# A change to a kernel

A Trainium2 kernel in Tile. Each change is traced through the code before it is run; then its result is given, and at the end why.

## The inputs

From the reference program:

~~~python
kernel_name = 'mk_conv_preact_d4_conv_nhwc96_7db3f0'
~~~

The reference program's inputs, by name, type and shape:

~~~text
x: float32 [8, 48, 48, 96]
L0_conv_in_proj_w: float32 [384, 96]
L0_conv_conv_w: float32 [192, 1, 3, 3]
L0_conv_conv_b: float32 [192]
L0_conv_x_proj_weight: float32 [4, 38, 192]
L0_conv_dt_projs_weight: float32 [4, 192, 6]
L0_conv_dt_projs_bias: float32 [4, 192]
L0_conv_A_logs: float32 [768, 16]
L0_conv_Ds: float32 [768]
L0_conv_out_norm_w: float32 [192]
L0_conv_out_norm_b: float32 [192]
L0_conv_out_proj_w: float32 [96, 192]
L1_conv_W1: float32 [384, 96]
L1_conv_b1: float32 [384]
L1_conv_W2: float32 [96, 384]
L1_conv_b2: float32 [96]
L1_conv_coef: float32 [384, 3]
L2_conv_in_w: float32 [4, 96, 384]
L2_conv_conv_w: float32 [4, 192, 4]
L2_conv_conv_b: float32 [4, 192]
L2_conv_xproj_w: float32 [4, 192, 38]
L2_conv_dt_w: float32 [4, 6, 192]
L2_conv_dt_b: float32 [4, 192]
L2_conv_A_log: float32 [4, 192, 16]
L2_conv_Dp: float32 [4, 192]
L2_conv_outp_w: float32 [4, 192, 96]
L2_conv_out_w: float32 [384, 96]
L2_conv_out_b: float32 [96]
L3_conv_in_proj_w: float32 [384, 96]
L3_conv_conv_w: float32 [192, 1, 3, 3]
L3_conv_conv_b: float32 [192]
L3_conv_x_proj_w: float32 [4, 38, 192]
L3_conv_dt_projs_w: float32 [4, 192, 6]
L3_conv_dt_projs_b: float32 [4, 192]
L3_conv_A_logs: float32 [768, 16]
L3_conv_Ds: float32 [768]
L3_conv_ln_g: float32 [192]
L3_conv_ln_b: float32 [192]
L3_conv_out_proj_w: float32 [96, 192]
~~~

## The kernel

This version passes the check below. Parts that the changes do not touch are left out, as marked.

~~~python
from contextlib import ExitStack
import numpy as np
import concourse.bass as bass
import concourse.tile as tile
from concourse import mybir
from concourse._compat import with_exitstack
F32 = mybir.dt.float32
AF = mybir.ActivationFunctionType
ALU = mybir.AluOpType
PSUM = bass.MemoryType.PSUM
DRAM = bass.MemoryType.DRAM
H, W, C = 48, 48, 96
L = H * W
DH = 96
NS = 16
NK = 4
R = 6
NBC = 2 * NS + R
P = 128
SEG = 48
BLKS = [(0, 10), (10, 10), (20, 10), (30, 10), (40, 8)]
BMAX = 480
WMAX = BMAX + 1
NG = 8
ORDER = [(0, sg) for sg in range(4)] + [(1, sg) for sg in range(3, -1, -1)]
LOAD_BC = (2, 3, 6, 7)
LOAD_DD = (3, 4)
NBUF = 6
UP = 96
UG = 73
UR = 7
NM = 3
FAR = 1e30
CH = 96
ON_POOL = {1: 1, 3: 2, 5: 1, 7: 2}
DIRS_SS = [(False, False), (True, False), (False, True), (True, True)]
DIRS_L2 = [(False, False), (False, True), (True, False), (True, True)]
def seq(t, col):
    if len(t.shape) == 2:
        return t.rearrange("p (h w) -> p w h" if col else "p (h w) -> p h w", w=W)
    return t.rearrange("p a (h w) -> p a w h" if col else "p a (h w) -> p a h w", w=W)
def rows(t, n):
    return t[:, :n].rearrange("p (r s) -> p r s", s=SEG)
class Block:
    def __init__(self, job, k, blk, first, last, rev):
        self.job, self.k, self.blk, self.first, self.last, self.rev = job, k, blk, first, last, rev
        self.r0, self.nr = BLKS[blk]
        self.n = self.nr * SEG
    def columns(self, restart):
        self.m = self.n + (0 if restart else 1)
        self.col = None if restart else self.n if self.rev else 0
        at = 0 if restart or self.rev else 1
        self.at = slice(at, at + self.n)
@with_exitstack
def vss_stack_kernel(ctx: ExitStack, tc: tile.TileContext, i: dict, out: bass.AP):
# ... lines 56 to 58 left out
    const = ctx.enter_context(tc.tile_pool(name="const", bufs=1))
    dram = ctx.enter_context(tc.tile_pool(name="dram", bufs=1, space=DRAM))
    small = ctx.enter_context(tc.tile_pool(name="small", bufs=1))
    def images(name):
        return [dram.tile([C, L], F32, tag=f"{name}{b}", name=f"{name}{b}") for b in range(nb)]
    x1, x2, x3 = images("x1"), images("x2"), images("x3")
    def weights(pool, names):
        w = {}
        for name in names:
            shape = list(i[name].shape)
            w[name] = pool.tile(shape, F32, tag=f"w_{name}", name=f"w_{name}")
            nc.sync.dma_start(w[name], i[name])
        return w
    wc = weights(const, ("gmat", "ident", "red"))
    eps5 = const.tile([P, 1], F32, tag="eps5", name="eps5")
    nc.gpsimd.memset(eps5, 1e-5)
    ones = const.tile([DH, 1], F32, tag="ones", name="ones")
    nc.gpsimd.memset(ones, 1.0 / (2 * DH))
    mean = const.tile([DH, DH], F32, tag="mean", name="mean")
    nc.gpsimd.memset(mean, 1.0 / (2 * DH))
    def negexp(a):
        nc.scalar.activation(a, a, AF.Exp)
        nc.scalar.mul(a, a, -1.0)
    def broadcast(pool, name):
        n = i[name].shape[1]
        t = pool.tile([DH, n], F32, tag=f"w_{name}", name=f"w_{name}")
        nc.sync.dma_start(t, i[name].to_broadcast([DH, n]))
        return t
    def group_norm(x, into, psum, behind=lambda step: step()):
        got = {}
        yield from norm_scale(x, got, psum, behind)
        for r0, nr in BLKS:
            nc.scalar.activation(into(r0, nr), x[:, r0:r0 + nr, :], AF.Identity, bias=got["shift"], scale=got["rs"])
            yield
    def norm_scale(x, got, psum, behind=lambda step: step()):
        def mean_of(v):
            def run():
                got["p"] = psum()
                nc.tensor.matmul(got["p"][:C, :1], lhsT=wc["gmat"], rhs=v, start=True, stop=True)
            behind(run)
        st = small.tile([C, 6, nc.vector.BN_STATS_DIM], F32, tag="st", name="st")
        for n in range(6):
            nc.vector.bn_stats(st[:, n, :], x[:, 8 * n:8 * n + 8, :])
            if n % 2:
                yield
        mv = small.tile([C, 2], F32, tag="mv", name="mv")
        nc.vector.bn_aggr(mv, st)
        yield
        mean_of(mv[:, 0:1])
        yield
        gm = small.tile([C, 1], F32, tag="gm", name="gm")
        nc.vector.tensor_copy(gm, got["p"][:C, :1])
        dev = small.tile([C, 1], F32, tag="dev", name="dev")
        nc.vector.tensor_sub(dev, mv[:, 0:1], gm)
        nc.vector.tensor_mul(dev, dev, dev)
        nc.vector.tensor_add(dev, dev, mv[:, 1:2])
        for _ in range(7):
            yield
        mean_of(dev)
        yield
        rs = small.tile([C, 1], F32, tag="rs", name="rs", bufs=2)
        nc.scalar.activation(rs, got["p"][:C, :1], AF.Sqrt, bias=eps5[:C])
        yield
        nc.vector.reciprocal(rs, rs)
        shift = small.tile([C, 1], F32, tag="shift", name="shift", bufs=2)
        nc.vector.scalar_tensor_tensor(shift, gm, -1.0, rs, ALU.mult, ALU.mult)
        got["rs"], got["shift"] = rs, shift
        yield
    def scans(dirs, restart, a, pools, ps, stage1, opening, done, side, tail):
# ... lines 128 to 134 left out
        carry = pools["carry"].tile([P, 24], F32, tag="carry", name="carry")
        zero = pools["carry"].tile([P, 6], F32, tag="zero", name="zero")
# ... lines 137 to 140 left out
        def load_dd(b, half):
            t = pools["dd"].tile([P, 3 * 2 * WMAX], F32, tag="dd", name="dd")
            nc.sync.dma_start(t[:, :6 * b.m], b.dd[half].unsqueeze(1).to_broadcast([32, 4, 6 * b.m]))
            b.got[half] = t[:, :6 * b.m].rearrange("p (g t m) -> p g t m", g=3, t=2)
        def load_bc(t):
            b, slot = blocks[t // NG], t % NG
            sg = ORDER[slot][1]
            other = t - slot + NG - 1 - slot
            n = min(free, key=lambda n: free[n])
            free[n] = other
            r = pools["bc"].tile([P, 2 * BMAX], F32, tag=f"bc{n}", name=f"bc{n}")
            rows4 = b.bcd[8 * sg:8 * sg + 8, :].rearrange("(s w) n -> s (w n)", w=2)
            nc.sync.dma_start(r[:, :2 * b.n], rows4.unsqueeze(0).to_broadcast([32, 4, 2 * b.n]))
            bcs[t] = bcs[other] = r[:, :2 * b.n].rearrange("p (w n) -> p w n", w=2)
        def copy_b(t):
            if t >= NG * len(blocks):
                return
            b, slot = blocks[t // NG], t % NG
            if slot == NG // 2:
                bps[t] = bps[t - 1]
                return
            bps[t] = ps("b", 1)
            nc.scalar.copy(bps[t][:, :b.n], bcs[t][:, 0, :b.n])
        def units(tile, b, lo, hi):
            return tile[:, lo * b.m:hi * b.m].rearrange("p (u m) -> p u m", m=b.m)
        def make_dbu(t, engine):
# ... lines 167 to 169 left out
            if t // 2 not in dbus:
                dbus[t // 2] = pools["dbu"].tile([P, 6 * WMAX], F32, tag="dbu", name="dbu")
# ... lines 172 to 179 left out
        def bring(t):
            if t >= nt or restart:
                return
            b, q = turns[t]
            o = units(dbus[t], b, 0, 6)[:, :, b.col]
            nc.scalar.copy(o, zero if b.first else carry[:, 6 * q:6 * q + 6])
        def make_da(t, pair):
            if t >= nt:
                return
            b, q = turns[t]
            da = ps("da", 2, 1024)
            das[t, pair] = da
            for u in (2 * pair, 2 * pair + 1):
                half, sg = ORDER[2 * q + u // 3]
                ci = half * 12 + sg * 3 + u % 3
                at = (u - 2 * pair) * b.m
                nc.scalar.activation(da[:, at:at + b.m], b.got[half][:, u % 3, 0, :], AF.Exp, scale=a[:, b.k, ci:ci + 1])
        def scan(t, pair):
            b, q = turns[t]
            da = das.pop((t, pair))[:, :2 * b.m]
            db = dbus[t][:, 2 * pair * b.m:(2 * pair + 2) * b.m]
            if b.rev:
                da, db = da[:, ::-1], db[:, ::-1]
            nc.vector.tensor_tensor_scan(db, da, db, 0.0, ALU.mult, ALU.add)
        def keep(t, sub):
            b, q = turns[t]
            if b.last or restart:
                return
            last = b.at.start if b.rev else b.at.stop - 1
            nc.scalar.copy(carry[:, 6 * q + 3 * sub:6 * q + 3 * sub + 3], units(dbus[t], b, 3 * sub, 3 * sub + 3)[:, :, last])
        def make_hc(t, sub):
            b, q = turns[t]
            n = b.n
            h = units(dbus[t], b, 3 * sub, 3 * sub + 3)[:, :, b.at]
            nc.gpsimd.tensor_mul(h, h, bcs.pop(2 * t + sub)[:, 1, :n].unsqueeze(1).to_broadcast([P, 3, n]))
        def finish(at):
            while ends:
                b, half = ends.pop()
                for n, step in done(b, half, ys.pop((b, half))):
                    later.setdefault(at + n, []).append(step)
        def reduce(t, sub):
            b, q = turns[t]
            n = b.n
            half, slot = q // 2, 2 * (q % 2) + sub
            if slot == 0:
                ys[b, half] = ps("y", 1)
                lhsT, rhs = opening(b, half)
                nc.tensor.matmul(ys[b, half][:DH, :n], lhsT=lhsT, rhs=rhs, start=True, stop=False)
            y = ys[b, half]
            hc = units(dbus[t], b, 3 * sub, 3 * sub + 3)
            for g in range(3):
                nc.tensor.matmul(y[32 * g:32 * g + 32, :n], lhsT=wc["red"], rhs=hc[:, g, b.at], start=False, stop=(slot == 3))
            if slot == 3:
                ends.append((b, half))
            if sub == 1:
                dbus.pop(t)
        steps = {}
        def plan(b, at):
            b.got = {}
            sources(b, pools)
            for n, step in stage1(b).items():
                steps.setdefault(at + n, []).append(step)
        def run(t):
            for step in steps.pop(t, []):
                step()
        for n, b in enumerate(blocks[:2]):
            plan(b, NG * (n - 2))
        for t in range(-2 * NG, 0):
            run(t)
        for half in range(2):
# ... lines 250 to 252 left out
        for n in range(2):
            copy_b(n)
            make_dbu(n, nc.vector)
            make_dbu(n, nc.gpsimd)
        copy_b(2)
        bring(0)
        make_da(0, 0)
        beside = None
        def aside(at):
            for step in later.pop(at, []):
                step()
            nblk, slot = at // NG + 1, at % NG
            if nblk < len(blocks):
                if slot in LOAD_BC:
                    load_bc(NG * nblk + LOAD_BC.index(slot))
                if slot in LOAD_DD:
                    load_dd(blocks[nblk], LOAD_DD.index(slot))
# ... lines 270 to 316 left out
    def scan_pools(stack):
        def pool(name, bufs, **kw):
            return stack.enter_context(tc.tile_pool(name=name, bufs=bufs, **kw))
        ps = pool("ps", 1, space=PSUM)
        def psum(tag, bufs, n=512):
            return ps.tile([P, n], F32, tag=tag, name=f"ps_{tag}", bufs=bufs)
        pools = {"dd": pool("dd", 3), "bc": pool("bc", 1), "dbu": pool("dbu", 4),
                 "carry": pool("carry", 1), "dds": pool("dds", 1), "bcl": pool("bcl", 1),
                 "dr": pool("dr", 4, space=DRAM)}
        return pools, psum
    def sources(b, pools):
        b.dd = [pools["dr"].tile([32, 6 * b.m], F32, tag=f"dd{half}_{b.n}", name=f"dd{half}") for half in range(2)]
        b.bcd = pools["dr"].tile([2 * NS, b.n], F32, tag=f"bcd_{b.n}", name="bcd")
    def store_dd(b, half):
        nc.sync.dma_start(b.dd[half].rearrange("j (g m) -> g j m", g=3), b.dds[:, half, :2 * b.m])
    def sizes(b, half):
        t = b.dds[:, half]
        return [t[:, n * b.m:(n + 1) * b.m][:, b.at] for n in range(2)]
    def make_du(b, half, u):
        n = b.n
        dt, du = sizes(b, half)
        nc.gpsimd.tensor_mul(rows(du, n), rows(dt, n), u)
        if b.col is None:
            at = SEG - 1 if b.rev else 0
            nc.gpsimd.memset(rows(dt, n)[:, :, at:at + 1], FAR)
        else:
            nc.gpsimd.memset(b.dds[:, half, :2 * b.m].rearrange("p (t m) -> p t m", t=2)[:, :, b.col:b.col + 1], FAR)
    def ss2d(l, xin, xout, b0=0):
        stack = ExitStack()
        pools, ps = scan_pools(stack)
        def pool(name, bufs, **kw):
            return stack.enter_context(tc.tile_pool(name=name, bufs=bufs, **kw))
        wt, big, zp, lnp, xio = pool("wt", 1), pool("big", 3), pool("z", 1), pool("ln", 2), pool("xio", 2)
        zdr = pool("zdr", 3, space=DRAM)
        w = weights(wt, [f"{l}_{n}" for n in ("in", "cb", "xp", "dtb", "a", "d", "nw", "nb", "out")])
        dtw = wt.tile([NBC, NK, 2, DH], F32, tag="dtw", name="dtw")
        nc.sync.dma_start(dtw[2 * NS:], i[f"{l}_dtw"])
        a = w[f"{l}_a"]
        negexp(a)
        dsum = wt.tile([DH, 2], F32, tag="dsum", name="dsum")
        nc.vector.tensor_reduce(dsum, w[f"{l}_d"], mybir.AxisListType.X, ALU.add)
        dskip = wt.tile([DH, 2, DH], F32, tag="dskip", name="dskip")
        for half in range(2):
            nc.scalar.activation(dskip[:, half, :], wc["ident"], AF.Identity, scale=dsum[:, half:half + 1])
        taps = broadcast(wt, f"{l}_cw").rearrange("p (t e) -> p t e", t=9)
        nc.vector.tensor_mul(taps, taps, w[f"{l}_in"][:, :2 * DH].unsqueeze(1).to_broadcast([DH, 9, 2 * DH]))
        wnb = wt.tile([DH, 2, C], F32, tag="wnb", name="wnb")
        for half in range(2):
            nc.scalar.activation(wnb[:, half, :], w[f"{l}_out"][:, half, :], AF.Identity, scale=w[f"{l}_nb"][:, half:half + 1])
        xpad = wt.tile([C, H + 2, W + 2], F32, tag="xpad", name="xpad")
        nc.gpsimd.memset(xpad, 0.0)
        us, yss, zs = {}, {}, {}
        def side_psum():
            return ps("side", 1)
        def front(b):
            x = xpad[:, 1:1 + H, 1:1 + W]
            yield from group_norm(x, lambda r0, nr: xpad[:, 1 + r0:1 + r0 + nr, 1:1 + W], side_psum)
        def load_x(b):
            nc.sync.dma_start(xpad[:, 1:1 + H, 1:1 + W], seq(xin[b], False))
        def conv(b):
            us[b] = big.tile([DH, 2, L], F32, tag="big", name="u")
            zs[b] = zdr.tile([DH, 2, L], F32, tag="z", name="zd")
            for r0, nr in BLKS:
                n = nr * SEG
                for half in range(2):
                    pu = side_psum()
                    for slot in range(7):
                        for tap in ((0,), (1, 2), (3,), (4, 5), (6,), (7, 8), ())[slot]:
                            dy, dx = tap // 3, tap % 3
                            nc.tensor.matmul(pu[:DH, :n], lhsT=taps[:, tap, half * DH:(half + 1) * DH],
                                             rhs=xpad[:, r0 + dy:r0 + dy + nr, dx:dx + W],
                                             start=(tap == 0), stop=(tap == 8))
                        if slot == 6:
                            pz = ps("s1", 1)
                            nc.tensor.matmul(pz[:DH, :n], lhsT=w[f"{l}_in"][:, (2 + half) * DH:(3 + half) * DH],
                                             rhs=xpad[:, 1 + r0:1 + r0 + nr, 1:1 + W], start=True, stop=True)
                        yield
                    s = slice(r0 * W, r0 * W + n)
                    nc.scalar.activation(us[b][:, half, s], pu[:DH, :n], AF.Silu, bias=w[f"{l}_cb"][:, half:half + 1])
                    z = zp.tile([DH, BMAX], F32, tag="z", name="z")
                    nc.scalar.activation(z[:, :n], pz[:DH, :n], AF.Silu)
                    yield
                    nc.sync.dma_start(zs[b][:, half, s], z[:, :n])
        def post(b):
            y = yss[b]
            var = small.tile([CH, L // CH], F32, tag="var", name="var")
            for r0, nr in BLKS:
                n = nr * SEG
                s = slice(r0 * W, r0 * W + n)
                pm = side_psum()
                for half in range(2):
                    nc.tensor.matmul(pm[:DH, :n], lhsT=mean, rhs=y[:, half, s], start=(half == 0), stop=(half == 1))
                yield
                yc = y[:, :, s]
                nc.vector.tensor_sub(yc, yc, pm[:DH, :n].unsqueeze(1).to_broadcast([DH, 2, n]))
                yield
                sq = lnp.tile([DH, 2, BMAX], F32, tag="sq", name="sq", bufs=1)
                nc.scalar.activation(sq[:, :, :n], yc, AF.Square)
                yield
                pv = side_psum()
                for c in range(n // CH):
                    for half in range(2):
                        nc.tensor.matmul(pv[:CH, c:c + 1], lhsT=sq[:, half, c * CH:(c + 1) * CH], rhs=ones,
                                         start=(half == 0), stop=(half == 1))
                yield
                nc.vector.tensor_copy(var[:, r0 * W // CH:(r0 * W + n) // CH], pv[:CH, :n // CH])
                yield
            nc.scalar.activation(var, var, AF.Sqrt, bias=eps5[:CH])
# ... lines 425 to 427 left out
            for r0, nr in BLKS:
                n = nr * SEG
                s = slice(r0 * W, r0 * W + n)
                z = lnp.tile([DH, 2, BMAX], F32, tag="zin", name="zin", bufs=1)
                nc.sync.dma_start(z[:, :, :n], zs[b][:, :, s])
                xi = xio.tile([C, BMAX], F32, tag="xi", name="xi")
# ... lines 434 to 476 left out
        def stage1(b):
            n = b.n
            u = seq(us[b.job], dirs[b.k][0])[:, :, b.r0:b.r0 + b.nr, :]
            got = {}
            def raw(half):
                got["p"] = ps("s1", 1)
                nc.tensor.matmul(got["p"][:DH, :n], lhsT=dtw[2 * NS:, b.k, half, :], rhs=b.bcl[2 * NS:, :n],
                                 start=True, stop=True)
            def biased(half):
                nc.scalar.activation(sizes(b, half)[0], got["p"][:DH, :n], AF.Identity,
                                     bias=w[f"{l}_dtb"][:, b.k, half:half + 1])
            def s0():
                got["p"] = ps("s1", 1)
                for half in range(2):
                    nc.tensor.matmul(got["p"][:NBC, :n], lhsT=w[f"{l}_xp"][:, b.k, half, :], rhs=u[:, half],
                                     start=(half == 0), stop=(half == 1))
            def s1():
                b.bcl = pools["bcl"].tile([NBC, BMAX], F32, tag="bcl", name="bcl")
                nc.scalar.copy(b.bcl[:, :n], got["p"][:NBC, :n])
            def s3():
                nc.sync.dma_start(b.bcd, b.bcl[:2 * NS, :n])
                b.dds = pools["dds"].tile([DH, 2, 2 * WMAX], F32, tag="dds", name="dds")
                biased(0)
            def s5():
                biased(1)
                both = b.dds[:, :, b.at]
                nc.scalar.activation(both, both, AF.Softplus)
            def du(half):
                return lambda: make_du(b, half, u[:, half])
            def store(half):
                return lambda: store_dd(b, half)
            return {0: s0, 1: s1, 2: lambda: raw(0), 3: s3, 4: lambda: raw(1), 5: s5, 6: du(0), 7: du(1),
                    NG + 1: store(0), NG + 2: store(1)}
        def so_far(b, half):
            if b.job not in yss:
                yss[b.job] = big.tile([DH, 2, L], F32, tag="big", name="ysum")
            return seq(yss[b.job][:, half], dirs[b.k][0])[:, b.r0:b.r0 + b.nr, :]
        def opening(b, half):
            if b.k == 0:
                return dskip[:, half, :], us[b.job][:, half, b.r0 * W:b.r0 * W + b.n]
            return wc["ident"], so_far(b, half)
        def done(b, half, y):
            nc.scalar.copy(so_far(b, half), rows(y[:DH], b.n))
            return []
        dirs = DIRS_SS
        load_x(0)
        for _ in front(0):
            pass
        for _ in conv(0):
            pass
        scans(dirs, False, a, pools, ps, stage1, opening, done, side, [])
        for _ in post(nb - 1):
            pass
        stack.close()
    def lines(xin, xout):
        stack = ExitStack()
        pools, ps = scan_pools(stack)
        def pool(name, bufs, **kw):
            return stack.enter_context(tc.tile_pool(name=name, bufs=bufs, **kw))
        wt, xpool, up, gp = pool("wt", 1), pool("x", 2), pool("u", 3), pool("gated", 1)
        w = weights(wt, [f"l2_{n}" for n in ("inz", "cb", "xp", "dtb", "a", "d", "outb")])
        dtw = wt.tile([NBC, NK, 2, DH], F32, tag="dtw", name="dtw")
        nc.sync.dma_start(dtw[2 * NS:], i["l2_dtw"])
        a = w["l2_a"]
        negexp(a)
        taps = broadcast(wt, "l2_cw").rearrange("p (k t e) -> p k t e", k=NK, t=4)
        diag = wt.tile([DH, NK, 2, DH], F32, tag="diag", name="diag")
        wo = wt.tile([DH, NK, 2, C], F32, tag="wo", name="wo")
        wl = {}
        for name in ("l2_outpt", "l2_out", "l2_inu"):
            shape = i[name].shape
            t = pools["dbu"].tile([P, 6 * WMAX], F32, tag="dbu", name="dbu")
            t = t[:shape[0], :int(np.prod(shape[1:]))]
            nc.sync.dma_start(t, i[name].rearrange("p k h c -> p (k h c)" if len(shape) == 4 else "p k c -> p (k c)"))
            wl[name] = t.rearrange("p (k h c) -> p k h c" if len(shape) == 4 else "p (k c) -> p k c",
                                   **dict(zip("kh", shape[1:-1])))
        for k in range(NK):
            nc.vector.tensor_mul(taps[:, k], taps[:, k], wl["l2_inu"][:, k].unsqueeze(1).to_broadcast([DH, 4, 2 * DH]))
            for half in range(2):
                nc.scalar.activation(diag[:, k, half, :], wc["ident"], AF.Identity, scale=w["l2_d"][:, k, half:half + 1])
                p = ps("s1", 2)
                nc.tensor.matmul(p[:DH, :C], lhsT=wl["l2_outpt"][:, k, half, :], rhs=wl["l2_out"][:, k, :],
                                 start=True, stop=True)
                nc.scalar.copy(wo[:, k, half, :], p[:DH, :C])
        pad, step = 3, W + 3
        xpads = []
        for n in range(2):
            t = wt.tile([C, (H + 2 * pad) * step + 2 * pad], F32, tag=f"xpad{n}", name=f"xpad{n}")
            nc.gpsimd.memset(t, 0.0)
            xpads.append(t)
        xs = {}
        def shift(t, dy, dx):
            at = (pad + dy) * step + pad + dx
            return t[:, at:at + H * step].rearrange("p (h w) -> p h w", w=step)[:, :, :W]
        def load_x(b):
            xs[b] = xpool.tile([C, L], F32, tag="x", name="x")
            nc.sync.dma_start(xs[b], xin[b])
        def front(b, behind=lambda step: step()):
            xp = xpads[b % 2]
            yield from group_norm(seq(xs[b], False), lambda r0, nr: shift(xp, 0, 0)[:, r0:r0 + nr, :], lambda: ps("s1", 2),
                                  behind)
        def stage1(b):
            n = b.n
            col, rev = dirs[b.k]
            xp = xpads[b.job % 2]
            got = {}
            def shifted(off):
                v = shift(xp, off, 0).rearrange("p h w -> p w h") if col else shift(xp, 0, off)
                return v[:, b.r0:b.r0 + b.nr, :]
            def conv(half):
                def run():
                    got["u", half] = ps("s1", 2)
                    for tap in range(4):
                        off = tap - 3 if not rev else 3 - tap
                        nc.tensor.matmul(got["u", half][:DH, :n], lhsT=taps[:, b.k, tap, half * DH:(half + 1) * DH],
                                         rhs=shifted(off), start=(tap == 0), stop=(tap == 3))
                return run
            def s2():
                b.ub = up.tile([DH, 2, BMAX], F32, tag="ub", name="ub")
                for half in range(2):
                    nc.scalar.activation(b.ub[:, half, :n], got["u", half][:DH, :n], AF.Silu,
                                         bias=w["l2_cb"][:, b.k, half:half + 1])
            def s3():
                got["p"] = ps("s1", 2)
                for half in range(2):
                    nc.tensor.matmul(got["p"][:NBC, :n], lhsT=w["l2_xp"][:, b.k, half, :], rhs=b.ub[:, half, :n],
                                     start=(half == 0), stop=(half == 1))
            def s4():
                b.bcl = pools["bcl"].tile([NBC, BMAX], F32, tag="bcl", name="bcl")
                nc.scalar.copy(b.bcl[:, :n], got["p"][:NBC, :n])
            def s5():
                s4()
                for half in range(2):
                    got[half] = ps("s1", 2)
                    nc.tensor.matmul(got[half][:DH, :n], lhsT=dtw[2 * NS:, b.k, half, :], rhs=b.bcl[2 * NS:, :n],
                                     start=True, stop=True)
            def s6():
                nc.sync.dma_start(b.bcd, b.bcl[:2 * NS, :n])
                b.dds = pools["dds"].tile([DH, 2, 2 * WMAX], F32, tag="dds", name="dds")
                for half in range(2):
                    nc.scalar.activation(sizes(b, half)[0], got[half][:DH, :n], AF.Softplus,
                                         bias=w["l2_dtb"][:, b.k, half:half + 1])
            def s7():
                for half in range(2):
                    got["z", half] = ps("s1", 2)
                    nc.tensor.matmul(got["z", half][:DH, :n], lhsT=w["l2_inz"][:, b.k, half * DH:(half + 1) * DH],
                                     rhs=shifted(0), start=True, stop=True)
                make_du(b, 0, rows(b.ub[:, 0], n))
            def s8():
                b.zb = up.tile([DH, 2, BMAX], F32, tag="zb", name="zb")
                for half in range(2):
                    nc.scalar.activation(b.zb[:, half, :n], got["z", half][:DH, :n], AF.Silu)
                make_du(b, 1, rows(b.ub[:, 1], n))
            def store(half):
                return lambda: store_dd(b, half)
            return {1: conv(0), 2: conv(1), 3: s2, 4: s3, 5: s5, 6: s6, 7: s7, 8: s8,
                    NG + 1: store(0), NG + 2: store(1)}
        def opening(b, half):
            return diag[:, b.k, half, :], b.ub[:, half, :b.n]
        gated, tail = {}, []
        def done(b, half, y):
            n = b.n
            if half == 0:
                gated[b] = gp.tile([DH, 2, BMAX], F32, tag="gated", name="gated")
# ... lines 641 to 644 left out
            def project():
                got["o"] = ps("s1", 2)
                t = gated.pop(b)
                for h in range(2):
                    nc.tensor.matmul(got["o"][:C, :n], lhsT=wo[:, b.k, h, :], rhs=t[:, h, :n], start=(h == 0), stop=(h == 1))
            def add():
                xv = seq(xs[b.job], dirs[b.k][0])[:, b.r0:b.r0 + b.nr, :]
                v = rows(got["o"][:C], n)
                if b.k == 0:
                    nc.vector.scalar_tensor_tensor(xv, v, w["l2_outb"], xv, ALU.add, ALU.add)
                else:
                    nc.vector.tensor_add(xv, xv, v)
                if b.k == NK - 1 and b.last:
                    nc.sync.dma_start(xout[b.job], xs[b.job])
            return [(2, project), (3, add)]
        def side(job):
            if job + 1 < nb:
                for _ in range(NG):
                    yield
                load_x(job + 1)
                for _ in range(3 * NG + 2):
                    yield
                yield from front(job + 1, tail.append)
        dirs = DIRS_L2
        load_x(0)
        for _ in front(0):
# ... lines 671 to 673 left out
    def spectral(xin, xout):
        stack = ExitStack()
        def pool(name, bufs, **kw):
            return stack.enter_context(tc.tile_pool(name=name, bufs=bufs, **kw))
        wt, xpool, xtp, xhp, upp, zp, row, pp, dr = (
            pool("wt", 1), pool("x", 4), pool("xt", 1), pool("xh", 1), pool("up", 2), pool("z", 1), pool("row", 2),
            pool("ps", 1, space=PSUM), pool("dr", 2, space=DRAM))
        def ps(tag, bufs):
            return pp.tile([P, 512], F32, tag=tag, name=f"ps_{tag}", bufs=bufs)
        w = weights(wt, ("l1_w1", "l1_w1h", "l1_b1", "l1_w2", "l1_b2", "l1_coef", "upt", "downt"))
        coef, w2 = w["l1_coef"], w["l1_w2"]
        w2q = wt.tile([P, NM, C], F32, tag="w2q", name="w2q")
        w2l = wt.tile([P, NM, C], F32, tag="w2l", name="w2l")
        c01 = wt.tile([P, NM], F32, tag="c01", name="c01")
# ... lines 688 to 692 left out
        wlin = wt.tile([C, C], F32, tag="wlin", name="wlin")
        p = ps("a", 2)
        for m in range(NM):
            nc.tensor.matmul(p[:C, :C], lhsT=w["l1_w1h"][:, m, :], rhs=w2l[:, m, :], start=(m == 0), stop=(m == NM - 1))
        nc.scalar.copy(wlin, p[:C, :C])
        p = ps("a", 2)
        for m in range(NM):
            nc.tensor.matmul(p[:C, :1], lhsT=w2[:, m, :], rhs=c01[:, m:m + 1], start=(m == 0), stop=(m == NM - 1))
        bias = wt.tile([C, 1], F32, tag="bias", name="bias")
        nc.vector.tensor_add(bias, p[:C, :1], w["l1_b2"])
        bands = [(h0, min(UR, UG - h0)) for h0 in range(0, UG, UR)]
        xs, xts, norms, ups, ydd, wls = {}, {}, {}, {}, {}, {}
        def load(b):
            if b >= nb:
                return
            xs[b] = xpool.tile([C, L], F32, tag="x", name="x")
            nc.sync.dma_start(xs[b], xin[b])
            xts[b] = xtp.tile([H, C, W], F32, tag="xt", name="xt")
            nc.sync.dma_start(xts[b], xin[b].rearrange("c (h w) -> h c w", w=W))
        def heighten(b):
            if b >= nb:
                return
            xh = xhp.tile([UG, W, C], F32, tag="xh", name="xh")
            xt = xts.pop(b)
            for n, c0 in enumerate(range(0, C, 10)):
                ncs = min(10, C - c0)
                pu = ps("a", 2)
                nc.tensor.matmul(pu[:UG, :ncs * W], lhsT=w["upt"], rhs=xt[:, c0:c0 + ncs, :], start=True, stop=True)
                o = xh[:, :, c0:c0 + ncs].rearrange("p w c -> p c w")
                v = rows(pu[:UG], ncs * W)
                if n % 2:
                    nc.scalar.copy(o, v)
                else:
                    nc.vector.tensor_copy(o, v)
                yield
            d = dr.tile([UG, W, C], F32, tag="upd", name="upd")
            nc.sync.dma_start(d, xh)
            ups[b] = upp.tile([W, UG, C], F32, tag="up", name="up")
            nc.sync.dma_start(ups[b], d.rearrange("h w c -> w h c"))
        def norm(b):
            if b >= nb:
                return
            norms[b] = {}
            yield from norm_scale(seq(xs[b], False), norms[b], lambda: ps("a", 2))
            wl = row.tile([C, C], F32, tag="wl", name="wl")
            nc.scalar.activation(wl, wlin, AF.Identity, scale=norms[b]["rs"])
            p = ps("a", 2)
            nc.tensor.matmul(p[:C, :1], lhsT=wlin, rhs=norms[b]["shift"], start=True, stop=True)
            bl = row.tile([C, 1], F32, tag="bl", name="bl")
            nc.vector.tensor_add(bl, bias, p[:C, :1])
            wls[b] = wl, bl
            yield
        def lower(b):
            if b < 0:
                return
            z = zp.tile([UG, W, C], F32, tag="z", name="z")
            nc.sync.dma_start(z, ydd.pop(b).rearrange("w h c -> h w c"))
            yield
            x, (wl, bl) = xs.pop(b), wls.pop(b)
            for w0 in range(0, W, 10):
                nw = min(10, W - w0)
                xv = seq(x, True)[:, w0:w0 + nw, :]
                po = ps("a", 2)
                nc.tensor.matmul(po[:C, :nw * H], lhsT=wl, rhs=xv, start=True, stop=False)
                for j in range(nw):
                    nc.tensor.matmul(po[:C, j * H:(j + 1) * H], lhsT=z[:, w0 + j, :], rhs=w["downt"],
                                     start=False, stop=(j == nw - 1))
                nc.vector.scalar_tensor_tensor(xv, rows(po[:C], nw * H), bl, xv, ALU.add, ALU.add)
                yield
            nc.sync.dma_start(xout[b], x)
        xus, hqs, yms = {}, {}, {}
        def widen(b, n):
            h0, nh = bands[n]
            px = ps("a", 2)
            for j in range(nh):
                nc.tensor.matmul(px[:C, j * UG:(j + 1) * UG], lhsT=ups[b][:, h0 + j, :], rhs=w["upt"], start=True, stop=True)
            xus[n] = row.tile([C, UR * UG], F32, tag="xu", name="xu")
            nc.vector.tensor_scalar(xus[n][:, :nh * UG], px[:C, :nh * UG], norms[b]["rs"], norms[b]["shift"], ALU.mult, ALU.add)
        def hidden(n):
            m7 = bands[n][1] * UG
            hqs[n] = row.tile([P, NM, UR * UG], F32, tag="hq", name="hq")
            xu = xus.pop(n)
            for m in range(NM):
                ph = ps("h", 3)
                nc.tensor.matmul(ph[:, :m7], lhsT=w["l1_w1"][:, m * P:(m + 1) * P], rhs=xu[:, :m7], start=True, stop=True)
                nc.scalar.activation(hqs[n][:, m, :m7], ph[:, :m7], AF.Square, bias=w["l1_b1"][:, m:m + 1])
        def narrow(n):
            nh = bands[n][1]
            hq = hqs.pop(n)
            yms[n] = row.tile([UG, UR * C], F32, tag="ym", name="ym")
            for part, j0 in enumerate(range(0, nh, 4)):
                j1 = min(nh, j0 + 4)
                py = ps("y", 3)
                for j in range(j0, j1):
                    for m in range(NM):
                        nc.tensor.matmul(py[:UG, (j - j0) * C:(j - j0 + 1) * C], lhsT=hq[:, m, j * UG:(j + 1) * UG],
                                         rhs=w2q[:, m, :], start=(m == 0), stop=(m == NM - 1))
                if part:
                    nc.scalar.copy(yms[n][:, j0 * C:j1 * C], py[:UG, :(j1 - j0) * C])
                else:
                    nc.vector.tensor_copy(yms[n][:, j0 * C:j1 * C], py[:UG, :(j1 - j0) * C])
        def slim(b, n):
            h0, nh = bands[n]
            ym = yms.pop(n)
            yd = row.tile([W, UR * C], F32, tag="yd", name="yd")
            for part, j0 in enumerate(range(0, nh, 4)):
                j1 = min(nh, j0 + 4)
                pd = ps("y", 3)
                nc.tensor.matmul(pd[:W, :(j1 - j0) * C], lhsT=w["downt"], rhs=ym[:, j0 * C:j1 * C], start=True, stop=True)
                if part:
                    nc.scalar.copy(yd[:, j0 * C:j1 * C], pd[:W, :(j1 - j0) * C])
                else:
                    nc.vector.tensor_copy(yd[:, j0 * C:j1 * C], pd[:W, :(j1 - j0) * C])
            nc.sync.dma_start(ydd[b][:, h0:h0 + nh, :], yd[:, :nh * C].rearrange("p (h c) -> p h c", c=C))
        load(0)
        for g in (heighten(0), norm(0)):
            for _ in g:
                pass
        load(1)
        last = len(bands) - 1
        for b in range(nb):
            ydd[b] = dr.tile([W, UG, C], F32, tag="ydd", name="ydd")
            beside = [lower(b - 1), heighten(b + 1)]
            norming = norm(b + 1)
            for n in range(-1, last + 3):
                if n + 1 <= last:
                    widen(b, n + 1)
                if 0 <= n <= last:
                    hidden(n)
                if 1 <= n <= last + 1:
                    narrow(n - 1)
                if n >= 2:
                    slim(b, n - 2)
                if n >= 0:
                    g = beside[n >= 6]
                    for _ in range(2):
                        next(g, None)
                        next(norming, None)
            for g in (*beside, norming):
                for _ in g:
                    pass
            load(b + 2)
        for _ in lower(nb - 1):
            pass
        stack.close()
# ... lines 838 to 841 left out
def _halves(a):
    a = a.reshape(*a.shape[:-1], 2, DH)
    return np.moveaxis(a, -1, 0)
def _per_chunk(a):
    a = a.reshape(NK, 2, 3, 32, 4, 4)
    return a.transpose(3, 5, 0, 1, 4, 2).reshape(P, NK, 24)
def _bc_first(a):
    bc = a[..., R:].reshape(*a.shape[:-1], 2, NS)
    return np.concatenate([np.moveaxis(bc, -2, -1).reshape(*a.shape[:-1], 2 * NS), a[..., :R]], axis=-1)
def _filters():
    n, m = np.arange(UG, dtype=np.float64), np.arange(H, dtype=np.float64)
    lo = UP // 4
    f = np.arange(-lo, lo + 1)
    wave = np.cos(2 * np.pi * (n[:, None] / UG - 2 * m[None, :] / UP)[..., None] * f)
    up = 2.0 / UP * wave.sum(-1)
    edge = np.where(np.abs(f) == lo, 0.5, 1.0)
    down = 1.0 / UG * (wave * edge).sum(-1)
    return np.float32(up.T), np.float32(down)
def _layouts(v):
    x = v["x"]
# ... lines 862 to 865 left out
    ):
        xp, dtw, dtb, nw, nb = (v[p + n] for n in names)
        d[f"{l}_in"] = v[p + "in_proj_w"].T
        d[f"{l}_cw"] = v[p + "conv_w"].reshape(2 * DH, 9).T.reshape(1, -1)
        d[f"{l}_cb"] = _halves(v[p + "conv_b"])
        d[f"{l}_xp"] = _bc_first(xp.reshape(NK, NBC, 2, DH).transpose(3, 0, 2, 1))
        d[f"{l}_dtw"] = dtw.reshape(NK, 2, DH, R).transpose(3, 0, 1, 2)
        d[f"{l}_dtb"] = _halves(dtb)
        d[f"{l}_a"] = _per_chunk(v[p + "A_logs"])
        d[f"{l}_d"] = _halves(v[p + "Ds"].reshape(NK, 2 * DH)).transpose(0, 2, 1)
        d[f"{l}_nw"] = _halves(nw)
        d[f"{l}_nb"] = _halves(nb)
        d[f"{l}_out"] = v[p + "out_proj_w"].reshape(C, 2, DH).transpose(2, 1, 0)
    p = "L2_conv_"
    d["l2_inu"], d["l2_inz"] = np.split(v[p + "in_w"].transpose(1, 0, 2), 2, axis=-1)
    d["l2_cw"] = v[p + "conv_w"].transpose(0, 2, 1).reshape(1, -1)
    d["l2_cb"] = _halves(v[p + "conv_b"])
    d["l2_xp"] = _bc_first(v[p + "xproj_w"].reshape(NK, 2, DH, NBC).transpose(2, 0, 1, 3))
    d["l2_dtw"] = v[p + "dt_w"].reshape(NK, R, 2, DH).transpose(1, 0, 2, 3)
    d["l2_dtb"] = _halves(v[p + "dt_b"])
    d["l2_a"] = _per_chunk(v[p + "A_log"])
    d["l2_d"] = _halves(v[p + "Dp"])
    d["l2_outpt"] = v[p + "outp_w"].reshape(NK, 2, DH, C).transpose(3, 0, 1, 2)
    d["l2_out"] = v[p + "out_w"].reshape(NK, C, C).transpose(1, 0, 2)
    d["l2_outb"] = v[p + "out_b"].reshape(C, 1)
    p = "L1_conv_"
# ... lines 892 to 894 left out
    d["l1_w2"] = v[p + "W2"].T.reshape(NM, P, C).transpose(1, 0, 2)
    d["l1_b2"] = v[p + "b2"].reshape(C, 1)
    d["l1_coef"] = v[p + "coef"].reshape(NM, P, 3).transpose(1, 0, 2)
    d["upt"], d["downt"] = _filters()
    d["ident"] = np.eye(C, dtype=np.float32)
    d["gmat"] = np.kron(np.eye(32), np.full((3, 3), 1 / 3)).astype(np.float32)
    d["red"] = np.repeat(np.eye(32, dtype=np.float32), 4, axis=0)
    return {k: np.ascontiguousarray(a) for k, a in d.items()}
def kernel(**inputs):
    import concourse.bacc as bacc
    from concourse.bass_utils import run_bass_kernel_spmd
    arrays = {f"in_{k}_dram": a for k, a in _layouts({k: np.asarray(a) for k, a in inputs.items()}).items()}
    nc = bacc.Bacc("TRN2", target_bir_lowering=False, num_devices=1)
    ins = {k[3:-5]: nc.dram_tensor(k, a.shape, mybir.dt.from_np(a.dtype), kind="ExternalInput").ap()
           for k, a in arrays.items()}
    nb = arrays["in_x_dram"].shape[0]
    out = nc.dram_tensor("out_0_dram", (nb, C, L), F32, kind="ExternalOutput").ap()
    with tile.TileContext(nc) as tc:
        vss_stack_kernel(tc, ins, out)
    r = run_bass_kernel_spmd(nc, [arrays], core_ids=[0])
    y = r.results[0]["out_0_dram"]
    return np.ascontiguousarray(y.reshape(nb, C, H, W).transpose(0, 2, 3, 1))
~~~

## The check

Each version is built for the chip and then run in the instruction-level simulator with its race detector on. The run must end, and the outputs must be finite and agree with the reference within bounds. A version can fail by a data race, a semaphore race, a deadlock, NaN or inf, wrong values, a read of memory that it has not written, or a refusal by the build. The simulator fills memory that was never written with NaN and refuses most reads of bytes that still belong to an earlier tile. Tile gives a tile its slot at its first write; tiles of one tag take their slots in the order in which the code first writes them, while other ready work may be reordered; a deadlock over slots is found when the kernel is built. The race detector takes semaphore waits and drains, with what follows from them, as order. Queue order serves between TensorE's matmuls and transposes, except in the row-tile case below; on another engine it does not order a compute instruction's write after an earlier compute instruction's read, whatever the distance. It also counts as data races, when nothing orders them, two engines on one PSUM bank and 32-partition quadrant, reads included; two matmuls from different row tiles of one tiling mode into one bank and quadrant; and two Pool instructions in which different Q7 cores both read or both write the same 16 partitions, the cores being counted from each operand's start partition. A wait on an engine's compute instruction covers its earlier compute instructions. Most reads of SBUF or PSUM bytes last written under another tensor's name are refused, padding included.

## Change 1, to the kernel above

~~~diff
--- before.py
+++ after.py
@@ -29,6 +29,7 @@
 UP = 96
 UG = 73
 UR = 7
+UCUT = (slice(0, 64), slice(64, UG))
 NM = 3
 FAR = 1e30
 CH = 96
@@ -81,8 +82,9 @@
         nc.scalar.mul(a, a, -1.0)
     def broadcast(pool, name):
         n = i[name].shape[1]
-        t = pool.tile([DH, n], F32, tag=f"w_{name}", name=f"w_{name}")
-        nc.sync.dma_start(t, i[name].to_broadcast([DH, n]))
+        t = pool.tile([P, n + P - DH], F32, tag=f"w_{name}", name=f"w_{name}")
+        nc.gpsimd.memset(t, 0.0)
+        nc.sync.dma_start(t[:DH, :n], i[name].to_broadcast([DH, n]))
         return t
     def group_norm(x, into, psum, behind=lambda step: step()):
         got = {}
@@ -228,7 +230,8 @@
             y = ys[b, half]
             hc = units(dbus[t], b, 3 * sub, 3 * sub + 3)
             for g in range(3):
-                nc.tensor.matmul(y[32 * g:32 * g + 32, :n], lhsT=wc["red"], rhs=hc[:, g, b.at], start=False, stop=(slot == 3))
+                nc.tensor.matmul(y[32 * g:32 * g + 32, :n], lhsT=wc["red"][:, :32], rhs=hc[:, g, b.at], start=False, stop=(slot == 3))
+            nc.tensor.matmul(y[DH:, :n], lhsT=wc["red"][:, 32:], rhs=hc[:, 2, b.at], start=(slot == 0), stop=(slot == 3))
             if slot == 3:
                 ends.append((b, half))
             if sub == 1:
@@ -358,21 +361,22 @@
         dskip = wt.tile([DH, 2, DH], F32, tag="dskip", name="dskip")
         for half in range(2):
             nc.scalar.activation(dskip[:, half, :], wc["ident"], AF.Identity, scale=dsum[:, half:half + 1])
-        taps = broadcast(wt, f"{l}_cw").rearrange("p (t e) -> p t e", t=9)
+        flat = broadcast(wt, f"{l}_cw")
+        taps = flat[:DH, :9 * 2 * DH].rearrange("p (t e) -> p t e", t=9)
         nc.vector.tensor_mul(taps, taps, w[f"{l}_in"][:, :2 * DH].unsqueeze(1).to_broadcast([DH, 9, 2 * DH]))
         wnb = wt.tile([DH, 2, C], F32, tag="wnb", name="wnb")
         for half in range(2):
             nc.scalar.activation(wnb[:, half, :], w[f"{l}_out"][:, half, :], AF.Identity, scale=w[f"{l}_nb"][:, half:half + 1])
-        xpad = wt.tile([C, H + 2, W + 2], F32, tag="xpad", name="xpad")
+        xpad = wt.tile([P, H + 2, W + 2], F32, tag="xpad", name="xpad")
         nc.gpsimd.memset(xpad, 0.0)
         us, yss, zs = {}, {}, {}
         def side_psum():
             return ps("side", 1)
         def front(b):
-            x = xpad[:, 1:1 + H, 1:1 + W]
-            yield from group_norm(x, lambda r0, nr: xpad[:, 1 + r0:1 + r0 + nr, 1:1 + W], side_psum)
+            x = xpad[:C, 1:1 + H, 1:1 + W]
+            yield from group_norm(x, lambda r0, nr: xpad[:C, 1 + r0:1 + r0 + nr, 1:1 + W], side_psum)
         def load_x(b):
-            nc.sync.dma_start(xpad[:, 1:1 + H, 1:1 + W], seq(xin[b], False))
+            nc.sync.dma_start(xpad[:C, 1:1 + H, 1:1 + W], seq(xin[b], False))
         def conv(b):
             us[b] = big.tile([DH, 2, L], F32, tag="big", name="u")
             zs[b] = zdr.tile([DH, 2, L], F32, tag="z", name="zd")
@@ -383,13 +387,14 @@
                     for slot in range(7):
                         for tap in ((0,), (1, 2), (3,), (4, 5), (6,), (7, 8), ())[slot]:
                             dy, dx = tap // 3, tap % 3
-                            nc.tensor.matmul(pu[:DH, :n], lhsT=taps[:, tap, half * DH:(half + 1) * DH],
+                            at = (2 * tap + half) * DH
+                            nc.tensor.matmul(pu[:, :n], lhsT=flat[:, at:at + P],
                                              rhs=xpad[:, r0 + dy:r0 + dy + nr, dx:dx + W],
                                              start=(tap == 0), stop=(tap == 8))
                         if slot == 6:
                             pz = ps("s1", 1)
                             nc.tensor.matmul(pz[:DH, :n], lhsT=w[f"{l}_in"][:, (2 + half) * DH:(3 + half) * DH],
-                                             rhs=xpad[:, 1 + r0:1 + r0 + nr, 1:1 + W], start=True, stop=True)
+                                             rhs=xpad[:C, 1 + r0:1 + r0 + nr, 1:1 + W], start=True, stop=True)
                         yield
                     s = slice(r0 * W, r0 * W + n)
                     nc.scalar.activation(us[b][:, half, s], pu[:DH, :n], AF.Silu, bias=w[f"{l}_cb"][:, half:half + 1])
@@ -539,7 +544,8 @@
         nc.sync.dma_start(dtw[2 * NS:], i["l2_dtw"])
         a = w["l2_a"]
         negexp(a)
-        taps = broadcast(wt, "l2_cw").rearrange("p (k t e) -> p k t e", k=NK, t=4)
+        flat = broadcast(wt, "l2_cw")
+        taps = flat[:DH, :NK * 4 * 2 * DH].rearrange("p (k t e) -> p k t e", k=NK, t=4)
         diag = wt.tile([DH, NK, 2, DH], F32, tag="diag", name="diag")
         wo = wt.tile([DH, NK, 2, C], F32, tag="wo", name="wo")
         wl = {}
@@ -561,7 +567,7 @@
         pad, step = 3, W + 3
         xpads = []
         for n in range(2):
-            t = wt.tile([C, (H + 2 * pad) * step + 2 * pad], F32, tag=f"xpad{n}", name=f"xpad{n}")
+            t = wt.tile([P, (H + 2 * pad) * step + 2 * pad], F32, tag=f"xpad{n}", name=f"xpad{n}")
             nc.gpsimd.memset(t, 0.0)
             xpads.append(t)
         xs = {}
@@ -573,7 +579,7 @@
             nc.sync.dma_start(xs[b], xin[b])
         def front(b, behind=lambda step: step()):
             xp = xpads[b % 2]
-            yield from group_norm(seq(xs[b], False), lambda r0, nr: shift(xp, 0, 0)[:, r0:r0 + nr, :], lambda: ps("s1", 2),
+            yield from group_norm(seq(xs[b], False), lambda r0, nr: shift(xp, 0, 0)[:C, r0:r0 + nr, :], lambda: ps("s1", 2),
                                   behind)
         def stage1(b):
             n = b.n
@@ -588,7 +594,8 @@
                     got["u", half] = ps("s1", 2)
                     for tap in range(4):
                         off = tap - 3 if not rev else 3 - tap
-                        nc.tensor.matmul(got["u", half][:DH, :n], lhsT=taps[:, b.k, tap, half * DH:(half + 1) * DH],
+                        at = ((b.k * 4 + tap) * 2 + half) * DH
+                        nc.tensor.matmul(got["u", half][:, :n], lhsT=flat[:, at:at + P],
                                          rhs=shifted(off), start=(tap == 0), stop=(tap == 3))
                 return run
             def s2():
@@ -620,7 +627,7 @@
                 for half in range(2):
                     got["z", half] = ps("s1", 2)
                     nc.tensor.matmul(got["z", half][:DH, :n], lhsT=w["l2_inz"][:, b.k, half * DH:(half + 1) * DH],
-                                     rhs=shifted(0), start=True, stop=True)
+                                     rhs=shifted(0)[:C], start=True, stop=True)
                 make_du(b, 0, rows(b.ub[:, 0], n))
             def s8():
                 b.zb = up.tile([DH, 2, BMAX], F32, tag="zb", name="zb")
@@ -726,7 +733,8 @@
                     nc.vector.tensor_copy(o, v)
                 yield
             d = dr.tile([UG, W, C], F32, tag="upd", name="upd")
-            nc.sync.dma_start(d, xh)
+            for s in UCUT:
+                nc.sync.dma_start(d[s], xh[s])
             ups[b] = upp.tile([W, UG, C], F32, tag="up", name="up")
             nc.sync.dma_start(ups[b], d.rearrange("h w c -> w h c"))
         def norm(b):
@@ -734,11 +742,11 @@
                 return
             norms[b] = {}
             yield from norm_scale(seq(xs[b], False), norms[b], lambda: ps("a", 2))
-            wl = row.tile([C, C], F32, tag="wl", name="wl")
+            wl = row.tile([C, C], F32, tag="wl", name="wl", bufs=3)
             nc.scalar.activation(wl, wlin, AF.Identity, scale=norms[b]["rs"])
             p = ps("a", 2)
             nc.tensor.matmul(p[:C, :1], lhsT=wlin, rhs=norms[b]["shift"], start=True, stop=True)
-            bl = row.tile([C, 1], F32, tag="bl", name="bl")
+            bl = row.tile([C, 1], F32, tag="bl", name="bl", bufs=3)
             nc.vector.tensor_add(bl, bias, p[:C, :1])
             wls[b] = wl, bl
             yield
@@ -746,8 +754,11 @@
             if b < 0:
                 return
             z = zp.tile([UG, W, C], F32, tag="z", name="z")
-            nc.sync.dma_start(z, ydd.pop(b).rearrange("w h c -> h w c"))
-            yield
+            d = ydd.pop(b).rearrange("w h c -> h w c")
+            for s in UCUT:
+                nc.sync.dma_start(z[s], d[s])
+            for _ in range(12):
+                yield
             x, (wl, bl) = xs.pop(b), wls.pop(b)
             for w0 in range(0, W, 10):
                 nw = min(10, W - w0)
@@ -812,8 +823,7 @@
         last = len(bands) - 1
         for b in range(nb):
             ydd[b] = dr.tile([W, UG, C], F32, tag="ydd", name="ydd")
-            beside = [lower(b - 1), heighten(b + 1)]
-            norming = norm(b + 1)
+            beside = [lower(b - 1), heighten(b + 1), norm(b + 1)]
             for n in range(-1, last + 3):
                 if n + 1 <= last:
                     widen(b, n + 1)
@@ -823,12 +833,9 @@
                     narrow(n - 1)
                 if n >= 2:
                     slim(b, n - 2)
-                if n >= 0:
-                    g = beside[n >= 6]
-                    for _ in range(2):
-                        next(g, None)
-                        next(norming, None)
-            for g in (*beside, norming):
+                for g in beside + beside:
+                    next(g, None)
+            for g in beside:
                 for _ in g:
                     pass
             load(b + 2)
@@ -898,7 +905,7 @@
     d["upt"], d["downt"] = _filters()
     d["ident"] = np.eye(C, dtype=np.float32)
     d["gmat"] = np.kron(np.eye(32), np.full((3, 3), 1 / 3)).astype(np.float32)
-    d["red"] = np.repeat(np.eye(32, dtype=np.float32), 4, axis=0)
+    d["red"] = np.repeat(np.eye(32, 64, dtype=np.float32), 4, axis=0)
     return {k: np.ascontiguousarray(a) for k, a in d.items()}
 def kernel(**inputs):
     import concourse.bacc as bacc
~~~

### Trace

1. Hunks in order.
   - `UCUT` is two slices, 0:64 and 64:73.
   - `broadcast` returns a [128, n+32] tile, zeroed by GpSimd and then loaded in [:96, :n].
   - `reduce` narrows `red` to 32 columns and adds one matmul into partitions 96:128 of the `y` bank.
   - `ss2d` and `lines` rename the tile `flat`, view `taps` inside it, make the `xpad` tiles 128 partitions high, and run the conv matmuls at K=128, M=128. Other users of `xpad` get `[:C]`.
   - `spectral` splits the `xh`→`d` and `ydd`→`z` DMAs, gives `wl` and `bl` three buffers, makes `lower` yield twelve times, and steps `lower`, `heighten` and `norm` twice per `n`, from `n = -1`.
   - `red` becomes [128, 64].

2. `broadcast`: do the wide reads stay in the tile and read written bytes? In `ss2d`, n = 9·192 = 1728, so the width is 1760. `at = (2 * tap + half) * DH` is 0 for the first trip, 9·96 = 864 for tap 4 half 1, and 17·96 = 1632 for tap 8 half 1. The last read ends at 1760, exactly the width. In `lines`, n = 3072 and the width is 3104. The last `at` is ((3·4+3)·2+1)·96 = 2976, ending at 3104. `nc.gpsimd.memset(t, 0.0)` writes all 128 partitions and all columns under that name before the DMA. The DMA overlaps the memset, so Tile orders the two. The multiply touches `flat[:DH, :1728]` through `taps`, and Tile orders that before the matmul that overlaps it. Closed.

3. Conv values. Is tap (t, half) still in the same columns? The old index `taps[:, tap, half*96:...]` is flat column tap·192 + half·96 = (2·tap+half)·96. It matches. For l2, k·768 + tap·192 + half·96 = ((4k+tap)·2+half)·96 also matches. Contraction rows 96..127 multiply zero weights by `xpad` rows 96..127. Those rows come from `nc.gpsimd.memset(xpad, 0.0)`, or the memset of each `xpad{n}`, over P partitions. The later printed writers, `load_x` and group norm's `into`, stop at C, so the rows remain zero and finite. Output columns 96..127 come from the neighbouring tap or the zero tail. They land in `pu[96:128]`, and the printed readers take `pu[:DH]` and `got["u", half][:DH]`. n is at most 480 fp32, which fits one bank. Closed.

4. Shapes after the height change. `shift(xp, ...)` keeps all partitions, so `shifted(off)` is [128, nr, 48] against lhsT [128, 128]. The z matmul has lhsT of 96 partitions and uses `shifted(0)[:C]`, which is 96. `pz` uses `xpad[:C, ...]`. The group norm target is `shift(xp, 0, 0)[:C, r0:r0 + nr, :]` and its source has 96 partitions. All agree.

5. `reduce`. Does the new start flag clear open sums? `opening` writes `y[:96]` with start=True, touching quadrants 0..2. Three matmuls with start=False add at 0, 32 and 64. Then `y[DH:]` covers 96..127 with `start=(slot == 0)`. The Trainium skill's PSUM page gives the zero region as the bank times the quadrants that the matmul writes, so only quadrant 3 is cleared. At slots 1 and 2 start is False and at slot 3 stop is True, so quadrant 3 is its own group. The three 32-column groups still sum into bits set by the opening matmul. Closed on values.

6. Operands of that matmul: lhsT `red[:, 32:]` is [128, 32], rhs is [128, n], and output start 96 is a permitted column tile. `np.eye(32, 64)` repeated four times gives [128, 64], columns 0..31 as before and 32..63 zero. `weights` sizes the tile from the array, so all 64 columns are loaded. The rhs `hc[:, 2, b.at]` was just read by g = 2, hence written and finite. Every matmul there has K=128 or K=96 starting at row 0, and TensorE order holds between them. The printed `done` of `ss2d` reads `y[:DH]`. The call comes after slot 3, and the same-bank access is serialized by Tile. The `dbu` release depends on all accessors of the tile, so it includes the new read. Closed.

7. Space. Growth is 128 bytes for `red` and 128 for `flat`. Taller tiles cost nothing extra per partition. Sums in `ss2d`: const 1416, small 272, dd 34632, bc 23040 if `NBUF` tiles, dbu 46176, carry 120, dds 7696, bcl 1920, wt about 25648, big 55296, z 1920, sq and zin 7680, xi 3840. That is 209656 against about 212,800, leaving about 3,100 before padding and what left-out lines of `post` allocate. The same count for `lines`: wt 48484, x 18432, u 23040, gated 3840, with the shared 115272, gives 209068. A 256-byte growth would matter only if unseen tiles fill the room almost exactly. This total cannot be completed, and it stays a small risk.

8. `spectral` space: wt 7080, x 36864, xt, xh and z 55296, up 56064, row 27104 plus wl 1152 and bl 12, with 1688 shared, about 185260. It fits.

9. Lifetimes of `wl` and `bl`. In iteration b, `lower(b-1)` holds wl(b-1), wl(b) waits for its turn, and `norm(b+1)` writes wl(b+1): three live, three buffers. wl(b+2) is made after the `for g in beside` drain has finished `lower(b-1)`. `rs` and `shift` have two: those of b are read by `widen(b, ...)`, and those of b+1 replace those of b-1, whose readers precede. `gm` and `dev` are single and renewed once per iteration. No cycle.

10. PSUM tag "a", two slots. `norm` writes `got["p"]` and yields. `heighten` may then take a tile before the code reaches `tensor_copy(gm, ...)`. Could this block for ever? Between the mean matmul and the `gm` copy the code takes at most one other "a" tile, and the two slots hold both. Meanwhile the other slot turns over, each tile having its evacuation within one step. The `Sqrt` read after `mean_of(dev)` is the same, with a free `rs` slot. No read of p depends on a later "a" tile. Closed.

11. Generators: there are 11 bands, `n` runs -1..12, so 28 steps each. `lower` yields 12 times and then five groups; `heighten` yields 10 times. All finish, and the drain covers any rest before `load(b + 2)`. `xs[b+1]` and `xts[b+1]` were loaded at the end of iteration b-1, or by `load(1)`. x needs b-1, b and b+1, and b+2 is loaded only after the drain has finished `lower(b-1)`: the four buffers are enough. `ups[b+1]` takes the slot of b-1. `ydd[b]` is first written in `slim` at n = 2.

12. Split DMAs: 0:64 and 64:73 cover all 73 rows once. Both sides of each have equal shapes [64, 48, 96] and [9, 48, 96]. The read of `d` into `ups[b]` overlaps both writes, and the `z` matmuls overlap both loads, so Tile waits for both. Descriptor counts, 64·48 over 16 engines and 9·48 over 9, are far below the limit.

13. Weighing: no certain fault appears. The riskiest new access is the start=True matmul into quadrant 3 of the open `y` bank, closed by `y[DH:, :n]` touching only that quadrant. The second is the SBUF total in `ss2d` and `lines`, which the printed lines leave just inside. The forecast is that the version passes.

Verdict before the run: it passes the check (chance of passing: 88 in 100).

### Result

The version passed the check. It also gave the right result on a Trainium2 chip.

## Why change 1 passed

A near version deadlocked:

~~~text
DeadlockException: Deadlock detected!
Tile wl_31607 (needed by I-31608, InstActivation from kernel.py::746) is waiting for a slot of tag 'wl' (without tag= or offset=, a tile's tag is its name) of pool 'row' (bufs=2); all of that tag's slots are held by wl_30491, wl_30908.
Tile bl_31611 (needed by I-31612, InstTensorTensor from kernel.py::750) is waiting for a slot of tag 'bl' (without tag= or offset=, a tile's tag is its name) of pool 'row' (bufs=2); all of that tag's slots are held by bl_30495, bl_30912.
[cut]
~~~

From that version to this one:

~~~diff
--- before.py
+++ after.py
@@ -743,9 +743,9 @@
             norms[b] = {}
             yield from norm_scale(seq(xs[b], False), norms[b], lambda: ps("a", 2))
-            wl = row.tile([C, C], F32, tag="wl", name="wl")
+            wl = row.tile([C, C], F32, tag="wl", name="wl", bufs=3)
             nc.scalar.activation(wl, wlin, AF.Identity, scale=norms[b]["rs"])
             p = ps("a", 2)
             nc.tensor.matmul(p[:C, :1], lhsT=wlin, rhs=norms[b]["shift"], start=True, stop=True)
-            bl = row.tile([C, 1], F32, tag="bl", name="bl")
+            bl = row.tile([C, 1], F32, tag="bl", name="bl", bufs=3)
             nc.vector.tensor_add(bl, bias, p[:C, :1])
             wls[b] = wl, bl
~~~

The easiest place to break was the life of `wl` and `bl`. `lower(b-1)` takes its pair by `wls.pop(b)` but, after twelve yields, first uses it on its 13th step; its five groups are steps 13 to 17. `norm(b+1)` passes the 15 yields of `norm_scale` and writes `wl` on its 16th step. Each round steps `lower` first, so group 5 still has to read the b-1 pair when the b+1 pair is written, while the b pair waits for its own `lower`. Three pairs are live, and `bufs=3` holds them.

The near version had the pool's two. Its message says so: `wl_31607` and `bl_31611` wait while `wl_30491`, `wl_30908` and `bl_30495`, `bl_30912` hold every slot. Likely these are b+1, b-1 and b. The rest of the cycle is cut from the message.

The rule comes from the message and the code: where the last readers of older tiles are written after a newer tile's first write and cannot run until that write has, a tag needs a slot for every such older tile, and one for that newer tile. The earlier kernel was safe with two because its `lower`, with a single yield first, ended on its 7th step (n = 3), and `norming` wrote `wl` only on its 16th (n = 7).

The trace in hindsight. The forecast was right. Step 9 decided it: "three live, three buffers", which is the count the near version's message confirms. It did not count the steps (16th of `norm` against 17th of `lower`) that make the overlap certain. Step 7 left the space total of `ss2d` open because lines of `post` are left out; the build that passed settles that it fits. Step 10 argued that tag "a" cannot block; the pass settles that for this schedule. The chip run gave the right result, so the quadrant 3 start in steps 5 and 13 also held there.

To carry over. When a change delays a consumer generator or starts a producer earlier, count steps to the consumer's last read and the producer's next first write, and give the tag one slot for each tile live between them.
